# A change to a kernel

A Trainium2 kernel in raw Bass. Each change is traced through the code before it is run; then its result is given, and at the end why.

## The inputs

From the reference program:

~~~python
kernel_name = 'mk_gnn_ffn_d2_gnn_r8_62f190'
~~~

The reference program's inputs, by name, type and shape:

~~~text
x: float32 [6250, 256]
src: int32 [100000]
dst: int32 [100000]
edge_attr_256: float32 [100000, 256]
L0_gnn_W_f: float32 [256, 128]
L0_gnn_a_src_f: float32 [4, 32]
L0_gnn_a_dst_f: float32 [4, 32]
L0_gnn_b_f: float32 [128]
L0_gnn_W_b: float32 [256, 128]
L0_gnn_a_src_b: float32 [4, 32]
L0_gnn_a_dst_b: float32 [4, 32]
L0_gnn_b_b: float32 [128]
L0_gnn_W_fuse: float32 [256, 256]
L0_gnn_b_fuse: float32 [256]
L0_gnn_gamma: float32 [256]
L0_gnn_beta: float32 [256]
L0_gnn_run_mean: float32 [256]
L0_gnn_run_var: float32 [256]
L0_ffn_Wg: float32 [256, 8]
L0_ffn_bg: float32 [8]
L0_ffn_W1: float32 [8, 256, 512]
L0_ffn_b1: float32 [8, 512]
L0_ffn_W2: float32 [8, 512, 256]
L0_ffn_b2: float32 [8, 256]
L1_gnn_Wq: float32 [256, 256]
L1_gnn_bq: float32 [256]
L1_gnn_Wk: float32 [256, 256]
L1_gnn_bk: float32 [256]
L1_gnn_Wv: float32 [256, 256]
L1_gnn_bv: float32 [256]
L1_gnn_We: float32 [256, 256]
L1_gnn_Ws: float32 [256, 256]
L1_gnn_bs: float32 [256]
L1_ffn_W_fx: float32 [256, 512]
L1_ffn_b_fx: float32 [512]
L1_ffn_W_x: float32 [256, 512]
L1_ffn_b_x: float32 [512]
L1_ffn_W_slice: float32 [64, 64]
L1_ffn_b_slice: float32 [64]
L1_ffn_W_q: float32 [64, 64]
L1_ffn_W_k: float32 [64, 64]
L1_ffn_W_v: float32 [64, 64]
L1_ffn_W_out: float32 [512, 256]
L1_ffn_b_out: float32 [256]
L1_ffn_temperature: float32 [1, 8, 1, 1]
~~~

## The kernel

This version passes the check below. Parts that the changes do not touch are left out, as marked.

~~~python
import concourse.bass as bass
from concourse import mybir
from contextlib import ExitStack
FP32 = mybir.dt.float32
BF16 = mybir.dt.bfloat16
I32 = mybir.dt.int32
ALU = mybir.AluOpType
ACT = mybir.ActivationFunctionType
AX = mybir.AxisListType
P = 128
N, D = 6250, 256
E = 100000
NI = -(-N // P)
NG, GT = 7, 7
assert NG * GT == NI
B = 8
T = 784
EP = P * T
NBLK = T // B
LO = 64
# ... lines 21 to 26 left out
LN_EPS = BN_EPS = 1e-5
EXP = 8
HID = 512
PARTS = (2, 3, 2)
# ... lines 31 to 35 left out
class Chip:
    def semaphores(self, phase, prefix):
        made = []
        def semaphore(name):
            made.append(self.nc.alloc_semaphore(prefix + name))
# ... lines 41 to 50 left out
def row_bcast(v, lo, n):
    return v[lo:lo + n].rearrange("(a n) -> a n", a=1).to_broadcast([P, n])
# ... lines 53 to 59 left out
    c.nc.vector.tensor_scalar(w["rstd"][:, 0:n], w["mv"][:, 0:n, 1], LN_EPS, None, ALU.add).then_inc(sqrt_in, 1)
# ... lines 61 to 63 left out
def over_groups(eng, prepare, step):
    prepare(0, 0)
    with eng.Fori(0, NG // 2) as i:
        for par in range(2):
            step(i * 2 + par, par, True)
    step(NG - 1, 0, False)
def turns(g, par, k):
    return (g // 2 + 1) * k if isinstance(g, int) else (g - par) * (k // 2) + k
# ... lines 72 to 79 left out
    tt, ts = c.nc.vector.tensor_tensor, c.nc.vector.tensor_scalar
# ... lines 81 to 96 left out
def count_targets(c):
    nc, A = c.nc, c.A
    U = 2
    key, rec = c.key, c.rec
    with ExitStack() as s:
        sb = lambda n, shape, dt=FP32: s.enter_context(nc.sbuf_tensor(n, shape, dt))
        oh = sb("s_oh", [P, U, P, B], BF16)
        ol = sb("s_ol", [P, U, LO, B], BF16)
        base = sb("s_base", [P, LO])
        full = (P - 1) * T
        with ExitStack() as s1:
            sb1 = lambda n, shape, dt=FP32: s1.enter_context(nc.sbuf_tensor(n, shape, dt))
# ... lines 109 to 204 left out
                def count(n):
                    if n >= U:
                        v.wait_ge(used, n - U + 1)
                    one_hots(c, oh[:, n % U, :, :], ol[:, n % U, :, :], n * B, 0).then_inc(made, 1)
# ... lines 209 to 266 left out
                def count(n):
                    pe.wait_ge(made, n + 1)
                    for j in range(B):
                        last = nc.tensor.matmul(psH[:, 0:LO], oh[:, n % U, :, j], ol[:, n % U, :, j], start=False, stop=False)
                    last.then_inc(used, 1)
# ... lines 272 to 286 left out
                def turn(g):
                    for n in range(g * GT, (g + 1) * GT):
                        pe.wait_ge(xr, n + 1)
                        if n >= 2:
                            pe.wait_ge(tc, n - 1)
                        for k in range(2):
                            last = nc.tensor.transpose(psT[n % 2][:, k * P:(k + 1) * P], xln[:, n % GT, k * P:(k + 1) * P], c.ident[:])
                        last.then_inc(tr, 1)
# ... lines 295 to 351 left out
        def rank_pass(k, rec_out):
            with ExitStack() as s2:
                sb2 = lambda n, shape, dt=FP32: s2.enter_context(nc.sbuf_tensor(f"s{k}_{n}", shape, dt))
# ... lines 355 to 486 left out
    tt = c.nc.vector.tensor_tensor
# ... lines 488 to 496 left out
        last = tt(large, lo, hi, ALU.max)
# ... lines 498 to 504 left out
        last = tt(turned(j, n - j), trim(lo), trim(hi), ALU.max)
# ... lines 506 to 514 left out
        last = exchange(c, v, cur, other, k, 1 << e)
# ... lines 516 to 521 left out
        sb = lambda n, shape, dt=FP32: s.enter_context(nc.sbuf_tensor(f"a0_{n}", shape, dt))
        sem = c.semaphores(s, "a0_")
# ... lines 524 to 554 left out
def graph_passes(c):
    nc, A = c.nc, c.A
    U, G, HH = 2, 16, 4
# ... lines 558 to 561 left out
    with ExitStack() as s:
        sb = lambda n, shape, dt=FP32: s.enter_context(nc.sbuf_tensor(f"g_{n}", shape, dt))
        sem = c.semaphores(s, "g_")
# ... lines 565 to 578 left out
        hist, tmp, base = sb("hist", [P, LO]), sb("tmp", [P, LO]), sb("base", [P, LO])
# ... lines 580 to 583 left out
        made, taken, hd, hc, off, bd, places, rows_done, rows_turned, cols_done, cols_turned, sorted_ = (sem(n) for n in (
            "made", "taken", "hd", "hc", "off", "bd", "places", "rows_done", "rows_turned", "cols_done", "cols_turned",
            "sorted"))
# ... lines 587 to 593 left out
        HB, FIRST, TURNS = 6, 18, 27
# ... lines 595 to 863 left out
    nc, A = c.nc, c.A
    U = 2
    with ExitStack() as s:
        sb = lambda n, shape, dt=FP32: s.enter_context(nc.sbuf_tensor("o_" + n, shape, dt))
        sem = c.semaphores(s, "o_")
        idx, rows = sb("idx", [P, U, B, 4], I32), sb("rows", [P, U, B, D])
        staged, so0, so1, g0, g1, free = (sem(n) for n in ("staged", "so0", "so1", "g0", "g1", "free"))
        so, got = [so0, so1], [g0, g1]
# ... lines 872 to 896 left out
def edge_pass(c):
    nc, A = c.nc, c.A
# ... lines 899 to 901 left out
    with ExitStack() as s:
        sb = lambda n, shape, dt=FP32: s.enter_context(nc.sbuf_tensor(f"e1_{n}", shape, dt))
        sem = c.semaphores(s, "e1_")
        pb = lambda n: s.enter_context(nc.psum_tensor(f"e1_{n}", [P, 512], FP32))
# ... lines 906 to 909 left out
        psT = [pb(f"psT{n}") for n in range(4)]
# ... lines 911 to 914 left out
        wv, before = sb("wv", [P, B, D]), sb("before", [P, D])
        st = sb("st", [P, U, B, SW])
        ld, gq0, gq1, eg0, eg1, used, exd, cwd, dnd, std, so0, so1, free, dump, tp, tcp, ep, ed = (
            sem(n) for n in ("ld", "gq0", "gq1", "eg0", "eg1", "used", "exd", "cwd", "dnd", "std", "so0",
                             "so1", "free", "dump", "tp", "tcp", "ep", "ed"))
# ... lines 920 to 1086 left out
        def _(pe):
            pe.wait_ge(ld, 16)
            with pe.Fori(0, NBLK // U) as i:
                for u in range(U):
                    blk = i * U + u
                    pe.wait_ge(eg[u], (i + 1) * 32)
                    def turn(m):
                        for j in range(2):
                            for k in range(2):
                                o = (2 * j + k) * P
                                last = nc.tensor.transpose(psT[m][:, o:o + P], ea[:, u, 2 * m + j, k * P:(k + 1) * P],
                                                           c.ident[:])
                        last.then_inc(tp, 1)
# ... lines 1100 to 1114 left out
def join_tails(c, layer, other_loads=None):
# ... lines 1116 to 1119 left out
    with ExitStack() as s:
        sb = lambda n, shape, dt=FP32: s.enter_context(nc.sbuf_tensor(f"j{layer}_{n}", shape, dt))
        sem = c.semaphores(s, f"j{layer}_")
        pb = lambda n: s.enter_context(nc.psum_tensor(f"j{layer}_{n}", [P, 512], FP32))
        nxt = sb("nxt", [P, nd], I32)
        last, opened, key, first, before = (sb(n, [P, nd]) for n in ("last", "open", "key", "first", "before"))
# ... lines 1126 to 1131 left out
        both, part = sb("both", [P, 2, nd, hd]), sb("part", [P, nd, wd + hd])
# ... lines 1133 to 1137 left out
        psG = [pb("psG0"), pb("psG1")]
        nz, nl, kd, kr, mr, xd, fd, sd, gd = (sem(n) for n in ("nz", "nl", "kd", "kr", "mr", "xd", "fd", "sd", "gd"))
# ... lines 1140 to 1264 left out
def combine_directions(c):
    nc, A = c.nc, c.A
    HH, ROW = 4, P + 8
    with ExitStack() as s:
        sb = lambda n, shape, dt=FP32: s.enter_context(nc.sbuf_tensor(f"c0_{n}", shape, dt))
        sem = c.semaphores(s, "c0_")
        pb = lambda n: s.enter_context(nc.psum_tensor(f"c0_{n}", [P, 512], FP32))
# ... lines 1272 to 1275 left out
        num, tmp = sb("num", [P, 2, GT, D]), sb("tmp", [P, GT, D])
        cT = sb("cT", [P, 2, GT * P])
# ... lines 1278 to 1290 stand in the diff
                sp.dma_start(endn[:, d, :], c.ends[d][1][0:NI * P].rearrange("(p i) -> p i", i=NI)).then_inc(ends_in, 16)
            def load_own(g, par):
                for d, tab in enumerate((c.t1, c.t2)):
                    sp.dma_start(own[:, par, d, :, :],
                                 tab.rearrange("(p i) w -> p (i w)", i=NI)[:, g * (GT * TW):(g + 1) * (GT * TW)]).then_inc(own_in[par], 16)
            load_own(0, 0)
            sp.dma_start(wf[:], A["L0_gnn_W_fuse"].rearrange("(k p) n -> p k n", p=P)).then_inc(ld, 16)
            for tile, name in ((bfuse, "b_fuse"), (mean, "run_mean"), (var, "run_var"), (gamma, "gamma"), (beta, "beta")):
                sp.dma_start(tile[:], row_bcast(A["L0_gnn_" + name], 0, D)).then_inc(ld, 16)
            with nc.allow_non_contiguous_dma("one word per partition"):
# ... lines 1301 to 1312 stand in the diff
                    pool.wait_ge(used, g - 1)
                c.alone(pool)
                for d in range(2):
                    for j in range(GT):
                        pool.indirect_dma_start(rows[:, g % 2, d, j, :], None, c.state0[d][0:EP + 1, :],
                                                bass.IndirectOffsetOnAxis(ap=endn[:, d, g * GT + j:g * GT + j + 1], axis=0)
                                                ).then_inc(got[g % 2], 16)
# ... lines 1320 to 1326 stand in the diff
            tt(bfuse[:], bfuse[:], mean[:], ALU.subtract)
            v.drain()
# ... lines 1329 to 1333 left out
            tt(beta[:], beta[:], bfuse[:], ALU.add)
            v.wait_ge(shift, 1)
            v.drain()
            tt(beta[:], beta[:], psF[0][:, 0:D], ALU.add).then_inc(shifted, 1)
# ... lines 1338 to 1345 stand in the diff
                v.drain()
                tt(top[:], best, eself[:], ALU.max)
                v.drain()
                tt(xa[:, 0], best, top[:], ALU.subtract)
                tt(xa[:, 1], eself[:], top[:], ALU.subtract).then_inc(xd, 1)
# ... lines 1351 to 1364 left out
                for d in range(2):
                    tt(hk(num_[:, :, d * P:(d + 1) * P]), hk(r[:, d, :, 0:P]), by(0, d), ALU.mult)
                    tt(hk(tmp[:, :, d * P:(d + 1) * P]), hk(o[:, d, :, 0:P]), by(1, d), ALU.mult)
                v.drain()
                v.sem_inc(used, 1)
                tt(num_, num_, tmp[:], ALU.add).then_inc(catd, 1)
            def fuse(g):
# ... lines 1372 to 1403 stand in the diff
            for k in range(2):
                last = nc.tensor.matmul(psF[0][:, 0:D], bcol[:, k:k + 1].to_broadcast([P, P]), wf[:, k, :],
# ... lines 1406 to 1428 stand in the diff
    layernorm_stats(c, v, w, lambda j: c.x[:, bass.ds((g * GT + j) * D, D)], GT, vin, root, g + 1)
    for j in range(GT):
        c.nc.vector.tensor_scalar(xln[:, j, 0:D], c.x[:, bass.ds((g * GT + j) * D, D)], w["mv"][:, j, 0:1],
                                  w["rstd"][:, j:j + 1], ALU.subtract, ALU.mult).then_inc(xr, 1)
# ... lines 1433 to 1447 left out
def experts(c):
    nc, A = c.nc, c.A
    HC = HID // P
    NT, R3 = TILES[-1], 3
    with ExitStack() as s:
# ... lines 1453 to 1465 stand in the diff
        hT = part(9 * D, 2 * HID).rearrange("p (u k n) -> p u k n", u=2, k=HC)
# ... lines 1467 to 1477 stand in the diff
        top, both = sb("top", [P, max(PARTS) * GT]), sb("both", [P, max(PARTS) * GT])
        cnt, tilef, begin, base = (sb(n, [P, EXP]) for n in ("cnt", "tilef", "begin", "base"))
        tilei = sb("tilei", [P, EXP], I32)
        count_up = sb("count_up", [P, NT])
        cmp = sb("cmp", [P, NT, EXP])
        which = sb("which", [P, NT])
# ... lines 1484 to 1491 stand in the diff
        lx, st = [sem(f"lx{r}") for r in range(R3)], [sem(f"st{r}") for r in range(R3)]
        block = s.enter_context(nc.Block())
        col = lambda i: c.x[:, i * D:(i + 1) * D]
        first_col = [sum(PARTS[:n]) * GT for n in range(len(PARTS) + 1)]
        part_of_tile = lambda t: max(n for n in range(len(PARTS)) if TILES[n] <= t)
        at_slot = lambda i, k: bass.IndirectOffsetOnAxis(ap=slot[:, i, k:k + 1], axis=0)
        tile_rows = lambda a, t: a[part_of_tile(t)][(t - TILES[part_of_tile(t)]) * P:(t - TILES[part_of_tile(t)] + 1) * P, :]
        part_of_col = lambda i: max(n for n in range(len(PARTS)) if first_col[n] <= i)
# ... lines 1500 to 1510 stand in the diff
                sp.dma_start(b2[:, e * D:(e + 1) * D], A["L0_ffn_b2"][e:e + 1, :].to_broadcast([P, D])).then_inc(ldw, 16)
            def load(t):
                n = part_of_tile(t)
                if t == TILES[n]:
                    for r in range(4):
                        sp.wait_ge(sc[r], 32 * of_ring(first_col[n + 1], r, 4))
                if t >= R3:
                    sp.wait_ge(xtd, t - R3 + 1)
                sp.dma_start(rows_in[:, t % R3, :], tile_rows(c.xs, t)).then_inc(lx[t % R3], 16)
# ... lines 1520 to 1527 stand in the diff
                if t + 2 < NT:
# ... lines 1529 to 1531 left out
            for r in range(R3):
# ... lines 1533 to 1547 stand in the diff
                for k in range(2):
                    pool.indirect_dma_start(c.xs[part_of_col(i)], at_slot(i, k), placed[:, i % 4, :], None).then_inc(sc[i % 4], 16)
            for n in range(len(PARTS)):
# ... lines 1551 to 1553 left out
                for i in range(first_col[n], first_col[n + 1]):
# ... lines 1555 to 1557 left out
                    for k in range(2):
                        pool.indirect_dma_start(got[:, i % 4, k, :], None, c.ys[n], at_slot(i, k)).then_inc(fg[i % 4], 16)
# ... lines 1560 to 1601 stand in the diff
                v.drain()
                nc.vector.tensor_tensor_scan(flat(pref[n]), flat(again[n]), flat(mask[n]), 0.0, ALU.mult, ALU.add)
                v.drain()
                copy(cnt[:], pref[n][:, :, k - 1]).then_inc(cd, 1)
# ... lines 1606 to 1638 left out
            def place(i):
                if i >= 4:
                    v.wait_ge(sc[i % 4], 32 * (i // 4))
                ts(placed[:, i % 4, :], col(i), mv[:, i, 0:1], rstd[:, i:i + 1], ALU.subtract, ALU.mult).then_inc(rowr, 1)
            def finish(i):
                v.wait_ge(fg[i % 4], 32 * (i // 4 + 1))
# ... lines 1645 to 1675 stand in the diff
                if t < NT:
                    expert[t] = v.value_load(table[0:1, t:t + 1], min_val=0, max_val=EXP - 1)
# ... lines 1678 to 1691 left out
                for n in range(len(PARTS) - 1):
                    i = first_col[n] + t - TILES[n + 1] - 6
                    if first_col[n] <= i < first_col[n + 1]:
                        finish(i)
            for i in range(first_col[-2], NI):
                finish(i)
# ... lines 1698 to 1712 stand in the diff
                    nc.scalar.activation(hid[:, t % 2, :], hid[:, t % 2, :], ACT.Gelu).then_inc(gl, 1)
                if t >= 1:
# ... lines 1715 to 1717 left out
                    nc.scalar.activation(hT[:, (t - 1) % 2, :, :].rearrange("p k n -> p (k n)"), psHT[(t - 1) % 2][:, :],
                                         ACT.Copy).then_inc(htc, 1)
# ... lines 1720 to 1749 stand in the diff
                if t >= 2:
                    pe.wait_ge(xtc, t - 1)
# ... lines 1752 to 1758 stand in the diff
            for t in range(NT + 2):
                if t < NT:
                    expert[t] = pe.value_load(table[0:1, t:t + 1], min_val=0, max_val=EXP - 1)
# ... lines 1762 to 1786 left out
def layer1_tables(c):
    nc, A = c.nc, c.A
    with ExitStack() as s:
        sb = lambda n, shape, dt=FP32: s.enter_context(nc.sbuf_tensor("q_" + n, shape, dt))
        sem = c.semaphores(s, "q_")
        pb = lambda n: s.enter_context(nc.psum_tensor("q_" + n, [P, 512], FP32))
        wall, ball = sb("w", [P, 2, 4 * D]), sb("b", [P, 4 * D])
        w = {"stats": sb("st", [P, GT, 6]), "mv": sb("mv", [P, GT, 2]), "rstd": sb("rs", [P, GT])}
        xln, xT = sb("xln", [P, GT, D]), sb("xT", [P, 2, 2, GT * P])
        start, slots = sb("start", [P, NI], I32), sb("slots", [P, 2, NI], I32)
        some, rank, zeros, ids = (sb(n, [P, NI]) for n in ("some", "rank", "zeros", "ids"))
# ... lines 1798 to 1800 left out
        psT = [pb("psT0"), pb("psT1")]
        psO = [[pb(f"psO{r}{n}") for n in range(2)] for r in range(2)]
        ld, vin, root, xr, tr, tc, mm, od, rows, st0, st1 = (sem(n) for n in (
# ... lines 1804 to 1819 left out
            def step(g, par, ahead):
                sp.wait_ge(rows, g + 1)
                sp.dma_start(c.kv.rearrange("(p i) w -> p (i w)", i=NI)[:, bass.ds(g * (2 * GT * D), 2 * GT * D)],
                             kvrow[:, par]).then_inc(st[par], 16)
# ... lines 1824 to 1879 left out
            def step(g, par, ahead):
                if ahead:
                    v.wait_ge(tr, (g + 1) * GT)
                    prepare(g + 1, 1 - par)
                v.wait_ge(st[par], turns(g, par, 16))
                v.wait_ge(q_free, g + 1)
                for j in range(GT):
                    v.wait_ge(mm, g * GT + j + 1)
                    o = psO[j % 2]
                    tt(qrow[:, par, j, :], o[0][:, 0:D], ball[:, 0:D], ALU.add)
                    tt(kvrow[:, par, j, 0:D], o[0][:, D:2 * D], ball[:, D:2 * D], ALU.add)
                    tt(kvrow[:, par, j, D:2 * D], o[1][:, 0:D], ball[:, 2 * D:3 * D], ALU.add)
                    tt(srow[:, j, :], o[1][:, D:2 * D], ball[:, 3 * D:4 * D], ALU.add).then_inc(od, 1)
                v.drain()
                nc.vector.tensor_scalar(qrow[:, par], qrow[:, par], float(C) ** -0.5, None, ALU.mult).then_inc(rows, 1)
                xg = c.x[:, bass.ds(g * (GT * D), GT * D)]
                tt(xg, xg, srow[:].rearrange("p i d -> p (i d)"), ALU.add)
                v.drain()
            over_groups(v, prepare, step)
        @block.scalar
        def _(act):
            def root_of(g, par):
                act.wait_ge(vin, g + 1)
                nc.scalar.activation(w["rstd"][:], w["rstd"][:], ACT.Sqrt).then_inc(root, 1)
                for j in range(GT):
                    act.wait_ge(tr, g * GT + j + 1)
                    nc.scalar.activation(xT[:, par, :, j * P:(j + 1) * P],
                                         psT[j % 2][:, 0:2 * P].rearrange("p (k n) -> p k n", k=2), ACT.Copy).then_inc(tc, 1)
            over_groups(act, root_of, lambda g, par, ahead: root_of(g + 1, 1 - par) if ahead else None)
        @block.tensor
        def _(pe):
# ... lines 1911 to 1914 left out
            def turn(g, j):
                pe.wait_ge(xr, g * GT + j + 1)
                if j >= 2:
                    pe.wait_ge(tc, g * GT + j - 1)
                for k in range(2):
                    last = nc.tensor.transpose(psT[j % 2][:, k * P:(k + 1) * P], xln[:, j, k * P:(k + 1) * P], c.ident[:])
                last.then_inc(tr, 1)
# ... lines 1922 to 1924 left out
            def step(g, par, ahead):
                pe.wait_ge(tc, (g + 1) * GT)
                for j in range(GT):
                    pe.wait_ge(od, g * GT + j + (1 if j else 2))
                    for n in range(2):
                        for k in range(2):
                            last = nc.tensor.matmul(psO[j % 2][n][:, :], xT[:, par, k, j * P:(j + 1) * P],
                                                    wall[:, k, n * 512:(n + 1) * 512], start=(k == 0), stop=(k == 1))
                    last.then_inc(mm, 1)
                    if ahead and j:
                        turn(g + 1, j - 1)
                if ahead:
                    turn(g + 1, GT - 1)
            pe.sem_inc(od, 2)
            over_groups(pe, prepare, step)
def reload_edges(c):
    nc = c.nc
    with ExitStack() as s:
        sb = lambda n, shape, dt=FP32: s.enter_context(nc.sbuf_tensor("r_" + n, shape, dt))
        sem = c.semaphores(s, "r_")
        opens, zeros, count = (sb(n, [P, T]) for n in ("opens", "zeros", "count"))
        prev, tot, offs = sb("prev", [P, 1], I32), sb("tot", [P, 1]), sb("offs", [P, 1])
        psN = s.enter_context(nc.psum_tensor("r_psN", [P, 512], FP32))
        rl, prev_set, counted, summed = (sem(n) for n in ("ld", "prev_set", "counted", "summed"))
# ... lines 1949 to 1983 left out
def slice_attention(c):
    nc, A = c.nc, c.A
    ones = D
    XW = D + 1
    with ExitStack() as s:
        sb = lambda n, shape, dt=FP32: s.enter_context(nc.sbuf_tensor("f_" + n, shape, dt))
        sem = c.semaphores(s, "f_")
# ... lines 1991 to 1998 left out
        ld = sem("ld")
# ... lines 2000 to 2015 left out
        with ExitStack() as s1:
# ... lines 2017 to 2019 left out
            t1, t1c, w1 = (sem(n) for n in ("t1", "t1c", "w1"))
# ... lines 2021 to 2063 left out
        w = {"stats": sb("st", [P, GT, 6]), "mv": sb("mv", [P, GT, 2]), "rstd": sb("rs", [P, GT])}
        xln, xT = sb("xln", [P, 2, GT, XW]), sb("xT", [P, 2, GT * P])
        real = sb("real", [P, NI])
        sums = sb("sums", [P, SQ, XW])
        with ExitStack() as s2:
            sb2 = lambda n, shape, dt=FP32: s2.enter_context(nc.sbuf_tensor("f2_" + n, shape, dt))
# ... lines 2070 to 2073 left out
            pb2 = lambda n: s2.enter_context(nc.psum_tensor("f2_" + n, [P, 512], FP32))
            psT = [pb2("psT0"), pb2("psT1")]
# ... lines 2076 to 2088 left out
                def step(g, par, ahead):
                    sp.wait_ge(wrc, (g + 1) * GT)
                    sp.dma_start(c.wT[:, bass.ds(g * (SQ * GT * P), SQ * GT * P)], wtT[:, par]).then_inc(st[par], 16)
# ... lines 2092 to 2139 left out
                def step(g, par, ahead):
                    if ahead:
                        receive(g + 1, 1 - par)
                        v.wait_ge(acc, g + 1)
                        normalize_group(c, v, w, xln[:, 1 - par], g + 1, vin, root, xr)
                    v.wait_ge(exd, g + 1)
                    nc.vector.tensor_reduce(dn[:], wt[:, par].rearrange("p i (h g) -> p i h g", g=SG), AX.X, ALU.add)
                    v.drain()
                    nc.vector.reciprocal(dn[:], dn[:])
                    v.drain()
                    tt(dn[:], dn[:], real[:, bass.ds(g * GT, GT)].unsqueeze(2).to_broadcast([P, GT, SH]), ALU.mult)
                    v.drain()
                    tt(hg(wt[:, par]), hg(wt[:, par]), ih(dn[:]), ALU.mult).then_inc(wd, 1)
                    if ahead:
                        logits(g + 1, 1 - par)
# ... lines 2155 to 2160 left out
            def _(act):
                def exps(g, par):
                    act.wait_ge(ex, g + 1)
                    nc.scalar.activation(flat(wt[:, par]), flat(wt[:, par]), ACT.Exp).then_inc(exd, 1)
# ... lines 2165 to 2167 left out
                def step(g, par, ahead):
                    if ahead:
                        root_and_copies(c, act, w, g + 1, vin, root, tr, tc, psT, xT)
                    act.wait_ge(st[par], turns(g, par, 16))
                    for j in range(GT):
                        act.wait_ge(wr, g * GT + j + 1)
                        nc.scalar.activation(wtT[:, par, :, j * P:(j + 1) * P],
                                             psT[j % 2][:, :].rearrange("p (q n) -> p q n", q=SQ), ACT.Copy).then_inc(wrc, 1)
                    if ahead:
                        exps(g + 1, 1 - par)
                over_groups(act, prepare, step)
            @block.tensor
            def _(pe):
                mm = nc.tensor.matmul
# ... lines 2182 to 2194 left out
                def step(g, par, ahead):
                    if ahead:
                        prepare(g + 1, 1 - par)
                    pe.wait_ge(wd, g + 1)
                    for j in range(GT):
                        if j >= 2:
                            pe.wait_ge(wrc, g * GT + j - 1)
                        for q in range(SQ):
                            last = nc.tensor.transpose(psT[j % 2][:, q * P:(q + 1) * P], wt[:, par, j, q * P:(q + 1) * P], c.ident[:])
                        last.then_inc(wr, 1)
                        for q in range(SQ):
                            last = mm(psS[q][:, 0:XW], wt[:, par, j, q * P:(q + 1) * P], xln[:, par, j, :], start=False, stop=False)
                    last.then_inc(acc, 1)
                    pe.wait_ge(wrc, (g + 1) * GT)
# ... lines 2209 to 2213 left out
        with ExitStack() as s3:
# ... lines 2215 to 2227 left out
            mv, step, back, fin = (sem("3" + n) for n in ("mv", "step", "back", "fin"))
# ... lines 2229 to 2242 left out
            def _(pe):
                mm, turn = nc.tensor.matmul, nc.tensor.transpose
# ... lines 2245 to 2328 left out
        with ExitStack() as s4:
# ... lines 2330 to 2332 left out
            lw = [lw0, lw1]
# ... lines 2334 to 2372 left out
            def _(v):
                tt = nc.vector.tensor_tensor
                for g in range(NG):
# ... lines 2376 to 2378 left out
                    for j in range(GT):
                        v.wait_ge(mmd, g * GT + j + 1)
                        xj = c.x[:, (g * GT + j) * D:(g * GT + j + 1) * D]
                        tt(xj, psO[j][:, 0:D], xj, ALU.add).then_inc(od, 1)
def build(nc, A, out):
    c = Chip()
    c.nc, c.A, c.out = nc, A, out
# ... lines 2386 to 2396 left out
    with ExitStack() as s:
        sb = lambda n, shape, dt=FP32: s.enter_context(nc.sbuf_tensor(n, shape, dt))
        c.x = sb("x", [P, NI * D])
        c.ident, c.tri, c.triT, c.cols = (sb(n, [P, P]) for n in ("ident", "tri", "triT", "cols"))
# ... lines 2401 to 2411 left out
        target_logits(c)
# ... lines 2413 to 2420 stand in the diff
        c.rec, c.sep, c.same = se("rec1", [P, T, 4], I32), se("sep1", [P, T]), se("same1", [P, T])
# ... lines 2422 to 2452 left out
~~~

## The check

Each version is built for the chip and then run in the instruction-level simulator with its race detector on. The run must end, and the outputs must be finite and agree with the reference within bounds. A version can fail by a data race, a semaphore race, a deadlock, NaN or inf, wrong values, a read of memory that it has not written, or a refusal by the build. The simulator fills memory that was never written with NaN and refuses most reads of bytes that still belong to an earlier tile.

## Change 1, to the kernel above

~~~diff
--- before.py
+++ after.py
@@ -1278,13 +1278,24 @@
         wf, bcol = sb("wf", [P, 2, D]), sb("bcol", [P, 2])
         mean, var, gamma, beta, bfuse = (sb(n, [P, D]) for n in ("mean", "var", "gamma", "beta", "bfuse"))
         psT = [pb("psT0"), pb("psT1")]
-        psF = [pb(f"psF{n}") for n in range(GT - 1)]
+        psF = [pb(f"psF{n}") for n in range(GT - 2)]
+        psG = pb("psG")
+        zln, zT, zstats = sb("zln", [P, GT, D]), sb("zT", [P, 2, GT * P]), sb("zstats", [P, GT, 6])
+        wg, bg, lower = sb("wg", [P, 2, EXP]), sb("bg", [P, EXP]), sb("lower", [P, EXP, EXP])
+        gate, rank = sb("gate", [P, GT, EXP]), sb("rank", [P, GT, EXP])
+        gt, eq = sb("gt", [P, GT, EXP, EXP]), sb("eq", [P, GT, EXP, EXP])
         ends_in, ld, var_in, var_out, ready, shift, shifted = (sem(n) for n in (
             "ends_in", "ld", "var_in", "var_out", "ready", "shift", "shifted"))
+        w1_in = sem("w1_in")
         got, own_in = [sem("got0"), sem("got1")], [sem("own0"), sem("own1")]
         used, xd, fd, catd, tr, tc, mm, fs = (sem(n) for n in ("used", "xd", "fd", "catd", "tr", "tc", "mm", "fs"))
+        zin, zroot, zready, ztr, ztc, gated, chosen, lower_made = (sem(n) for n in (
+            "zin", "zroot", "zready", "ztr", "ztc", "gated", "chosen", "lower_made"))
         block = s.enter_context(nc.Block())
-        home = lambda j: psF[j % (GT - 1)][:, 0:D]
+        home = lambda g, j: psF[(g * GT + j) % (GT - 2)][:, 0:D]
+        part_of = lambda g: max(k for k in range(len(PARTS)) if sum(PARTS[:k]) <= g)
+        turns_before = lambda g: (2 * g - 1) * GT if g else 0
+        row_turns = lambda g: turns_before(g + 1) + (GT if g + 1 < NG else 0)
         @block.sync
         def _(sp):
             for d in range(2):
@@ -1301,12 +1312,22 @@
                 for k, name in enumerate(("L0_gnn_b_f", "L0_gnn_b_b")):
                     sp.dma_start(bcol[:, k:k + 1], A[name].rearrange("(p a) -> p a", a=1)).then_inc(ld, 16)
             load_own(1, 1)
+            sp.dma_start(wg[:], A["L0_ffn_Wg"].rearrange("(k p) n -> p k n", p=P)).then_inc(ld, 16)
+            sp.dma_start(bg[:], row_bcast(A["L0_ffn_bg"], 0, EXP)).then_inc(ld, 16)
+            for e in range(EXP):
+                sp.dma_start(c.w1[:, e * 2 * HID:(e + 1) * 2 * HID].rearrange("p (k n) -> p k n", k=2),
+                             A["L0_ffn_W1"][e].rearrange("(k p) n -> p k n", p=P)).then_inc(w1_in, 16)
             for g in range(2, NG):
                 sp.wait_ge(used, g - 1)
                 load_own(g, g % 2)
             sp.wait_ge(own_in[0], 32 * (NG // 2 + 1))
+            sp.wait_ge(w1_in, 16 * EXP)
         @block.gpsimd
         def _(pool):
+            nc.gpsimd.memset(lower[:], 1.0)
+            pool.drain()
+            nc.gpsimd.affine_select(out=lower[:], in_=lower[:], compare_op=ALU.is_gt, fill=0.0, base=0,
+                                    pattern=[[1, EXP], [-1, EXP]], channel_multiplier=0).then_inc(lower_made, 1)
             pool.wait_ge(ends_in, 32)
             for g in range(NG):
                 if g >= 2:
@@ -1320,7 +1341,7 @@
         @block.vector
         def _(v):
             tt, ts = nc.vector.tensor_tensor, nc.vector.tensor_scalar
-            v.wait_ge(ld, 128)
+            v.wait_ge(ld, 160)
             ts(var[:], var[:], BN_EPS, None, ALU.add).then_inc(var_in, 1)
             v.wait_ge(var_out, 1)
             nc.vector.reciprocal(var[:], var[:])
@@ -1338,8 +1359,8 @@
             def weigh(g, par):
                 r, o, num_ = rows[:, par], own[:, par], num[:, par]
                 best = r[:, :, :, ROW - HH:ROW]
-                v.wait_ge(got[par], turns(g, par, 2 * GT * 16))
-                v.wait_ge(own_in[par], turns(g, par, 32))
+                v.wait_ge(got[par], 2 * GT * 16 * (g // 2 + 1))
+                v.wait_ge(own_in[par], 32 * (g // 2 + 1))
                 tt(eself[:], o[:, :, :, P:P + HH], o[:, :, :, P + HH:TW], ALU.add)
                 v.drain()
                 nc.vector.scalar_tensor_tensor(out=eself[:], in0=eself[:], scalar=0.2, in1=eself[:], op0=ALU.mult, op1=ALU.max)
@@ -1372,32 +1393,87 @@
                 v.drain()
                 for j in range(GT):
                     v.wait_ge(mm, g * GT + j + 1)
-                    xj = c.x[:, bass.ds((g * GT + j) * D, D)]
-                    tt(tmp[:, j, :], home(j), beta[:], ALU.add).then_inc(fs, 1)
+                    xj = c.x[:, (g * GT + j) * D:(g * GT + j + 1) * D]
+                    tt(tmp[:, j, :], home(g, j), beta[:], ALU.add).then_inc(fs, 1)
                     v.drain()
                     nc.vector.scalar_tensor_tensor(out=xj, in0=tmp[:, j, :], scalar=0.0, in1=xj, op0=ALU.max, op1=ALU.add)
-            def step(g, par, ahead):
-                if ahead:
-                    weigh(g + 1, 1 - par)
+                v.drain()
+            def normalize(g):
+                js = range(g * GT, (g + 1) * GT)
+                for i in js:
+                    nc.vector.bn_stats(zstats[:, i - g * GT, :], c.x[:, i * D:(i + 1) * D])
+                v.drain()
+                for i in js:
+                    nc.vector.bn_aggr(c.mv[:, i, :], zstats[:, i - g * GT, :])
+                v.drain()
+                ts(c.rstd[:, g * GT:(g + 1) * GT], c.mv[:, g * GT:(g + 1) * GT, 1], LN_EPS, None, ALU.add).then_inc(zin, 1)
+            def normalized(g):
+                v.wait_ge(zroot, g + 1)
+                nc.vector.reciprocal(c.rstd[:, g * GT:(g + 1) * GT], c.rstd[:, g * GT:(g + 1) * GT])
+                if g:
+                    v.wait_ge(ztr, g * GT)
+                v.drain()
+                for i in range(g * GT, (g + 1) * GT):
+                    ts(zln[:, i - g * GT, :], c.x[:, i * D:(i + 1) * D], c.mv[:, i, 0:1], c.rstd[:, i:i + 1],
+                       ALU.subtract, ALU.mult).then_inc(zready, 1)
+            def choose(g):
+                n = part_of(g)
+                o = (g - sum(PARTS[:n])) * GT
+                v.wait_ge(gated, g + 1)
+                tt(gate[:], psG[:, 0:GT * EXP].rearrange("p (i e) -> p i e", e=EXP),
+                   bg[:].unsqueeze(1).to_broadcast([P, GT, EXP]), ALU.add).then_inc(chosen, 1)
+                v.drain()
+                gj = gate[:].unsqueeze(2).to_broadcast([P, GT, EXP, EXP])
+                gi = gate[:].unsqueeze(3).to_broadcast([P, GT, EXP, EXP])
+                tt(gt[:], gj, gi, ALU.is_gt)
+                tt(eq[:], gj, gi, ALU.is_equal)
+                v.drain()
+                tt(eq[:], eq[:], lower[:].unsqueeze(1).to_broadcast([P, GT, EXP, EXP]), ALU.mult)
+                v.drain()
+                tt(gt[:], gt[:], eq[:], ALU.add)
+                v.drain()
+                nc.vector.tensor_reduce(rank[:], gt[:], AX.X, ALU.add)
+                v.drain()
+                ts(c.mask[n][:, :, o:o + GT].rearrange("p e i -> p i e"), rank[:], 1.5, None, ALU.is_lt)
+            v.wait_ge(lower_made, 1)
+            weigh(0, 0)
+            for g in range(NG):
+                if g + 1 < NG:
+                    weigh(g + 1, (g + 1) % 2)
                 fuse(g)
-            over_groups(v, weigh, step)
+                normalize(g)
+                if g:
+                    choose(g - 1)
+                normalized(g)
+            choose(NG - 1)
             v.drain()
         @block.scalar
         def _(act):
             act.wait_ge(var_in, 1)
             nc.scalar.activation(var[:], var[:], ACT.Sqrt).then_inc(var_out, 1)
-            def exps(g, par):
+            def exps(g):
                 act.wait_ge(xd, g + 1)
                 nc.scalar.activation(xa[:].rearrange("p a b i h -> p (a b i h)"),
                                      xa[:].rearrange("p a b i h -> p (a b i h)"), ACT.Exp).then_inc(fd, 1)
-            def step(g, par, ahead):
-                if ahead:
-                    exps(g + 1, 1 - par)
+            def root_of(g):
+                act.wait_ge(zin, g + 1)
+                nc.scalar.activation(c.rstd[:, g * GT:(g + 1) * GT], c.rstd[:, g * GT:(g + 1) * GT], ACT.Sqrt).then_inc(zroot, 1)
+            def turned_rows(g):
+                for j in range(GT):
+                    act.wait_ge(ztr, g * GT + j + 1)
+                    nc.scalar.activation(zT[:, :, j * P:(j + 1) * P], psT[(row_turns(g) + j) % 2][:, 0:2 * P].rearrange("p (k n) -> p k n", k=2), ACT.Copy).then_inc(ztc, 1)
+            exps(0)
+            for g in range(NG):
+                if g + 1 < NG:
+                    exps(g + 1)
                 for j in range(GT):
                     act.wait_ge(tr, g * GT + j + 1)
-                    nc.scalar.activation(cT[:, :, j * P:(j + 1) * P],
-                                         psT[j % 2][:, 0:2 * P].rearrange("p (k n) -> p k n", k=2), ACT.Copy).then_inc(tc, 1)
-            over_groups(act, exps, step)
+                    nc.scalar.activation(cT[:, :, j * P:(j + 1) * P], psT[(turns_before(g) + j) % 2][:, 0:2 * P]
+                                         .rearrange("p (k n) -> p k n", k=2), ACT.Copy).then_inc(tc, 1)
+                if g:
+                    turned_rows(g - 1)
+                root_of(g)
+            turned_rows(NG - 1)
         @block.tensor
         def _(pe):
             pe.wait_ge(ready, 1)
@@ -1406,23 +1482,67 @@
                                         start=(k == 0), stop=(k == 1))
             last.then_inc(shift, 1)
             pe.wait_ge(shifted, 1)
-            pe.sem_inc(fs, GT)
-            def step(g, par, ahead):
+            def freed(number):
+                early, late = number
+                if early:
+                    pe.wait_ge(tc, early)
+                if late:
+                    pe.wait_ge(ztc, late)
+            def copies_before(n):
+                early = late = 0
+                for g in range(NG):
+                    for kind in ("num", "z"):
+                        if kind == "z" and g == 0:
+                            continue
+                        count = min(GT, max(0, n - early - late))
+                        if kind == "num":
+                            early += count
+                        else:
+                            late += count
+                return early, n - early
+            def turn_sums(g):
                 pe.wait_ge(catd, g + 1)
                 for j in range(GT):
-                    if j >= 2:
-                        pe.wait_ge(tc, g * GT + j - 1)
+                    n = turns_before(g) + j
+                    if n >= 2:
+                        freed(copies_before(n - 1))
                     for k in range(2):
-                        last = nc.tensor.transpose(psT[j % 2][:, k * P:(k + 1) * P], num[:, par, j, k * P:(k + 1) * P], c.ident[:])
+                        last = nc.tensor.transpose(psT[n % 2][:, k * P:(k + 1) * P], num[:, g % 2, j, k * P:(k + 1) * P], c.ident[:])
                     last.then_inc(tr, 1)
+            def fuse(g):
                 for j in range(GT):
                     pe.wait_ge(tc, g * GT + j + 1)
-                    pe.wait_ge(fs, g * GT + (GT if j == 0 else j + 1 if j < GT - 1 else GT + 1))
+                    if g * GT + j >= GT - 2:
+                        pe.wait_ge(fs, g * GT + j - (GT - 2) + 1)
                     for k in range(2):
-                        last = nc.tensor.matmul(home(j), cT[:, k, j * P:(j + 1) * P], wf[:, k, :],
+                        last = nc.tensor.matmul(home(g, j), cT[:, k, j * P:(j + 1) * P], wf[:, k, :],
                                                 start=(k == 0), stop=(k == 1))
                     last.then_inc(mm, 1)
-            over_groups(pe, lambda g, par: None, step)
+            def turn_rows(g):
+                for j in range(GT):
+                    n = row_turns(g) + j
+                    pe.wait_ge(zready, g * GT + j + 1)
+                    freed(copies_before(n - 1))
+                    for k in range(2):
+                        last = nc.tensor.transpose(psT[n % 2][:, k * P:(k + 1) * P], zln[:, j, k * P:(k + 1) * P], c.ident[:])
+                    last.then_inc(ztr, 1)
+            def gates(g):
+                pe.wait_ge(ztc, (g + 1) * GT)
+                if g:
+                    pe.wait_ge(chosen, g)
+                for j in range(GT):
+                    for k in range(2):
+                        last = nc.tensor.matmul(psG[:, j * EXP:(j + 1) * EXP], zT[:, k, j * P:(j + 1) * P], wg[:, k, :],
+                                                start=(k == 0), stop=(k == 1))
+                last.then_inc(gated, 1)
+            for g in range(NG):
+                turn_sums(g)
+                fuse(g)
+                if g:
+                    turn_rows(g - 1)
+                    gates(g - 1)
+            turn_rows(NG - 1)
+            gates(NG - 1)
 def ones_row(c):
     return c.one[0:1, 0:1].to_broadcast([1, P])
 def normalize_group(c, v, w, xln, g, vin, root, xr):
@@ -1453,13 +1573,10 @@
         sb = lambda n, shape, dt=FP32: s.enter_context(nc.sbuf_tensor("m_" + n, shape, dt))
         sem = c.semaphores(s, "m_")
         pb = lambda n: s.enter_context(nc.psum_tensor("m_" + n, [P, 512], FP32))
-        w1, w2 = sb("w1", [P, EXP * 2 * HID]), sb("w2", [P, EXP * HC * D])
+        w1, w2 = c.w1, sb("w2", [P, EXP * HC * D])
         b1, b2 = sb("b1", [P, EXP * HID]), sb("b2", [P, EXP * D])
-        wg, bg = sb("wg", [P, 2, EXP]), sb("bg", [P, EXP])
         work = sb("work", [P, 2 * 2 * GT * D])
         part = lambda lo, n: work[:, lo:lo + n]
-        xln = part(0, 2 * GT * D).rearrange("p (u j d) -> p u j d", u=2, j=GT)
-        xTr = part(2 * GT * D, 2 * GT * D).rearrange("p (u k n) -> p u k n", u=2, k=2)
         rows_in = part(0, R3 * D).rearrange("p (r d) -> p r d", r=R3)
         xT = part(3 * D, 2 * D).rearrange("p (u k n) -> p u k n", u=2, k=2)
         hid = part(5 * D, 2 * HID).rearrange("p (u n) -> p u n", u=2)
@@ -1467,11 +1584,7 @@
         rows_out = part(13 * D, R3 * D).rearrange("p (r d) -> p r d", r=R3)
         got = part(16 * D, 8 * D).rearrange("p (r k d) -> p r k d", r=4, k=2)
         placed = sb("placed", [P, 4, D])
-        stats, mv, rstd = sb("stats", [P, GT, 6]), sb("mv", [P, NI, 2]), sb("rstd", [P, NI])
-        gate, rank = sb("gate", [P, GT, EXP]), sb("rank", [P, GT, EXP])
-        gt, eq = sb("gt", [P, GT, EXP, EXP]), sb("eq", [P, GT, EXP, EXP])
-        lower = sb("lower", [P, EXP, EXP])
-        mask = [sb(f"mask{n}", [P, EXP, k * GT]) for n, k in enumerate(PARTS)]
+        mv, rstd, mask = c.mv, c.rstd, c.mask
         pref = [sb(f"pref{n}", [P, EXP, k * GT]) for n, k in enumerate(PARTS)]
         again = [sb(f"again{n}", [P, EXP, k * GT]) for n, k in enumerate(PARTS)]
         val = sb("val", [P, EXP, max(PARTS) * GT])
@@ -1484,8 +1597,7 @@
         table = sb("table", [P, NT], I32)
         slot = sb("slot", [P, NI, 2], I32)
         psX, psH, psHT, psY = ([pb(f"ps{n}{k}") for k in range(2)] for n in ("X", "H", "HT", "Y"))
-        ld, ldw, lw, vin, root, xr, tr, tc, gd, md, cd, off, ready, rowr = (sem(n) for n in (
-            "ld", "ldw", "lw", "vin", "root", "xr", "tr", "tc", "gd", "md", "cd", "off", "ready", "rowr"))
+        ldw, lw, cd, off, ready, rowr = (sem(n) for n in ("ldw", "lw", "cd", "off", "ready", "rowr"))
         xtd, xtc, hd, hb, gl, htd, htc, yd, yb, fu = (sem(n) for n in (
             "xtd", "xtc", "hd", "hb", "gl", "htd", "htc", "yd", "yb", "fu"))
         sc, fg = [sem(f"sc{r}") for r in range(4)], [sem(f"fg{r}") for r in range(4)]
@@ -1500,11 +1612,7 @@
         of_ring = lambda n, r, size: len(range(r, n, size))
         @block.sync
         def _(sp):
-            sp.dma_start(wg[:], A["L0_ffn_Wg"].rearrange("(k p) n -> p k n", p=P)).then_inc(ld, 16)
-            sp.dma_start(bg[:], row_bcast(A["L0_ffn_bg"], 0, EXP)).then_inc(ld, 16)
             for e in range(EXP):
-                sp.dma_start(w1[:, e * 2 * HID:(e + 1) * 2 * HID].rearrange("p (k n) -> p k n", k=2),
-                             A["L0_ffn_W1"][e].rearrange("(k p) n -> p k n", p=P)).then_inc(ldw, 16)
                 sp.dma_start(w2[:, e * HC * D:(e + 1) * HC * D].rearrange("p (k n) -> p k n", k=HC),
                              A["L0_ffn_W2"][e].rearrange("(k p) n -> p k n", p=P)).then_inc(ldw, 16)
                 sp.dma_start(b1[:, e * HID:(e + 1) * HID], A["L0_ffn_b1"][e:e + 1, :].to_broadcast([P, HID])).then_inc(ldw, 16)
@@ -1520,8 +1628,7 @@
             def store(t):
                 sp.wait_ge(yb, t + 1)
                 sp.dma_start(tile_rows(c.ys, t), rows_out[:, t % R3, :]).then_inc(st[t % R3], 16)
-            sp.wait_ge(ldw, 64 * EXP)
-            sp.wait_ge(md, NG)
+            sp.wait_ge(ldw, 48 * EXP)
             load(0)
             load(1)
             for t in range(NT + 3):
@@ -1533,15 +1640,12 @@
                 sp.wait_ge(st[r], 16 * of_ring(NT, r, R3))
         @block.gpsimd
         def _(pool):
-            nc.gpsimd.memset(lower[:], 1.0)
             nc.gpsimd.iota(count_up[:], [[1, NT]], base=0, channel_multiplier=0, allow_small_or_imprecise_dtypes=True)
             for n in range(len(PARTS)):
                 nc.gpsimd.memset(again[n][:], 1.0)
             pool.drain()
             for n in range(len(PARTS)):
-                nc.gpsimd.memset(again[n][:, :, 0:1], 0.0)
-            nc.gpsimd.affine_select(out=lower[:], in_=lower[:], compare_op=ALU.is_gt, fill=0.0, base=0,
-                                    pattern=[[1, EXP], [-1, EXP]], channel_multiplier=0).then_inc(lw, 1)
+                nc.gpsimd.memset(again[n][:, :, 0:1], 0.0).then_inc(lw, 1)
             for i in range(NI):
                 pool.wait_ge(rowr, i + 1)
                 c.alone(pool)
@@ -1560,42 +1664,6 @@
         @block.vector
         def _(v):
             tt, ts, copy = nc.vector.tensor_tensor, nc.vector.tensor_scalar, nc.vector.tensor_copy
-            def normalize(g):
-                js = range(g * GT, (g + 1) * GT)
-                for j in js:
-                    nc.vector.bn_stats(stats[:, j - g * GT, :], col(j))
-                v.drain()
-                for j in js:
-                    nc.vector.bn_aggr(mv[:, j, :], stats[:, j - g * GT, :])
-                v.drain()
-                ts(rstd[:, g * GT:(g + 1) * GT], mv[:, g * GT:(g + 1) * GT, 1], LN_EPS, None, ALU.add).then_inc(vin, 1)
-                v.wait_ge(root, g + 1)
-                nc.vector.reciprocal(rstd[:, g * GT:(g + 1) * GT], rstd[:, g * GT:(g + 1) * GT])
-                if g >= 2:
-                    v.wait_ge(tr, (g - 1) * GT)
-                v.drain()
-                for j in js:
-                    ts(xln[:, g % 2, j - g * GT, :], col(j), mv[:, j, 0:1], rstd[:, j:j + 1],
-                       ALU.subtract, ALU.mult).then_inc(xr, 1)
-            def choose(g):
-                n = max(k for k in range(len(PARTS)) if first_col[k] <= g * GT)
-                o = g * GT - first_col[n]
-                v.wait_ge(gd, g + 1)
-                tt(gate[:], psY[g % 2][:, 0:GT * EXP].rearrange("p (i e) -> p i e", e=EXP),
-                   bg[:].unsqueeze(1).to_broadcast([P, GT, EXP]), ALU.add)
-                v.drain()
-                gj = gate[:].unsqueeze(2).to_broadcast([P, GT, EXP, EXP])
-                gi = gate[:].unsqueeze(3).to_broadcast([P, GT, EXP, EXP])
-                tt(gt[:], gj, gi, ALU.is_gt)
-                tt(eq[:], gj, gi, ALU.is_equal)
-                v.drain()
-                tt(eq[:], eq[:], lower[:].unsqueeze(1).to_broadcast([P, GT, EXP, EXP]), ALU.mult)
-                v.drain()
-                tt(gt[:], gt[:], eq[:], ALU.add)
-                v.drain()
-                nc.vector.tensor_reduce(rank[:], gt[:], AX.X, ALU.add)
-                v.drain()
-                ts(mask[n][:, :, o:o + GT].rearrange("p e i -> p i e"), rank[:], 1.5, None, ALU.is_lt).then_inc(md, 1)
             def slots(n):
                 k, tiles = PARTS[n] * GT, TILES[n + 1] - TILES[n]
                 flat = lambda a: a[:].rearrange("p e i -> p (e i)")
@@ -1645,31 +1713,23 @@
                 tt(col(i), got[:, i % 4, 0, :], col(i), ALU.add)
                 v.drain()
                 tt(col(i), got[:, i % 4, 1, :], col(i), ALU.add).then_inc(fu, 1)
-            v.wait_ge(lw, 1)
-            v.wait_ge(ld, 32)
-            normalize(0)
-            normalize(1)
-            choose(0)
-            normalize(2)
-            choose(1)
+            v.wait_ge(lw, len(PARTS))
             slots(0)
-            for g in range(3, NG):
-                for i in range(3 * (g - 3), 3 * (g - 2)):
-                    place(i)
-                normalize(g)
-                choose(g - 1)
-            for i in range(3 * (NG - 3), first_col[1]):
+            for i in range(4):
                 place(i)
-            choose(NG - 1)
             for n in range(1, len(PARTS)):
                 slots(n)
+                for i in range(4 * n, 4 * n + 4):
+                    place(i)
+            for i in range(4 * len(PARTS), first_col[1]):
+                place(i)
             expert = {}
             def turned_rows(t):
                 v.wait_ge(xtd, t + 1)
                 if t >= 2:
                     v.wait_ge(hd, t - 1)
                 copy(xT[:, t % 2, :, :].rearrange("p k n -> p (k n)"), psX[t % 2][:, 0:D]).then_inc(xtc, 1)
-            v.wait_ge(ldw, 64 * EXP)
+            v.wait_ge(ldw, 48 * EXP)
             v.wait_ge(ready, len(PARTS))
             turned_rows(0)
             for t in range(NT + 2):
@@ -1698,15 +1758,6 @@
             v.drain()
         @block.scalar
         def _(act):
-            for g in range(NG):
-                act.wait_ge(vin, g + 1)
-                nc.scalar.activation(rstd[:, g * GT:(g + 1) * GT], rstd[:, g * GT:(g + 1) * GT], ACT.Sqrt).then_inc(root, 1)
-                if g >= 2:
-                    act.wait_ge(gd, g - 1)
-                for j in range(GT):
-                    act.wait_ge(tr, g * GT + j + 1)
-                    nc.scalar.activation(xTr[:, g % 2, :, j * P:(j + 1) * P],
-                                         psX[j % 2][:, 0:2 * P].rearrange("p (k n) -> p k n", k=2), ACT.Copy).then_inc(tc, 1)
             for t in range(NT + 1):
                 if t < NT:
                     act.wait_ge(hb, t + 1)
@@ -1720,30 +1771,11 @@
         @block.tensor
         def _(pe):
             mm, turn = nc.tensor.matmul, nc.tensor.transpose
-            pe.wait_ge(ld, 32)
             def count(n):
                 pe.wait_ge(cd, n + 1)
                 mm(psHT[0][:, 0:EXP], c.triT[:], cnt[:], start=True, stop=True)
                 mm(psHT[0][:, EXP:2 * EXP], c.one[:, 0:1].to_broadcast([P, P]), cnt[:], start=True, stop=True).then_inc(off, 1)
-            for g in range(NG):
-                for j in range(GT):
-                    pe.wait_ge(xr, g * GT + j + 1)
-                    if g * GT + j >= 2:
-                        pe.wait_ge(tc, g * GT + j - 1)
-                    for k in range(2):
-                        last = turn(psX[j % 2][:, k * P:(k + 1) * P], xln[:, g % 2, j, k * P:(k + 1) * P], c.ident[:])
-                    last.then_inc(tr, 1)
-                pe.wait_ge(tc, (g + 1) * GT)
-                if g >= 2:
-                    pe.wait_ge(md, g - 1)
-                for j in range(GT):
-                    for k in range(2):
-                        last = mm(psY[g % 2][:, j * EXP:(j + 1) * EXP], xTr[:, g % 2, k, j * P:(j + 1) * P], wg[:, k, :],
-                                  start=(k == 0), stop=(k == 1))
-                last.then_inc(gd, 1)
-                if g == 2:
-                    count(0)
-            for n in range(1, len(PARTS)):
+            for n in range(len(PARTS)):
                 count(n)
             def turn_rows(t):
                 pe.wait_ge(lx[t % R3], 16 * (t // R3 + 1))
@@ -1752,7 +1784,7 @@
                 for k in range(2):
                     last = turn(psX[t % 2][:, k * P:(k + 1) * P], rows_in[:, t % R3, k * P:(k + 1) * P], c.ident[:])
                 last.then_inc(xtd, 1)
-            pe.wait_ge(ldw, 64 * EXP)
+            pe.wait_ge(ldw, 48 * EXP)
             pe.wait_ge(ready, len(PARTS))
             expert = {}
             turn_rows(0)
@@ -2413,8 +2445,12 @@
         graph_passes(c)
         join_tails(c, 0)
         edges.close()
-        combine_directions(c)
-        experts(c)
+        with ExitStack() as chosen:
+            sx = lambda n, shape: chosen.enter_context(nc.sbuf_tensor("x_" + n, shape, FP32))
+            c.w1, c.mv, c.rstd = sx("w1", [P, EXP * 2 * HID]), sx("mv", [P, NI, 2]), sx("rstd", [P, NI])
+            c.mask = [sx(f"mask{n}", [P, EXP, k * GT]) for n, k in enumerate(PARTS)]
+            combine_directions(c)
+            experts(c)
         layer1_tables(c)
         edges = s.enter_context(ExitStack())
         se = lambda n, shape, dt=FP32: edges.enter_context(nc.sbuf_tensor(n, shape, dt))
~~~

### Trace

1. Hunks in order.
   - `combine_directions` tiles: `psF` goes from 6 to 5 banks and `psG` is added. New SBUF tiles are `zln, zT, zstats, wg, bg, lower, gate, rank, gt, eq`. Nine semaphores are added, and `home` now takes `(g, j)`.
   - sync: `wg`, `bg` on `ld`; eight `c.w1` loads on `w1_in`, with a final wait of 128.
   - gpsimd: builds `lower`, increments `lower_made`.
   - vector: `ld` 160, integer group loop, `normalize`, `choose`, `normalized`.
   - scalar: `root_of`, `turned_rows`. tensor: `freed`, `turn_rows`, `gates`.
   - `experts`: gating removed, `c.w1/c.mv/c.rstd/c.mask` used, `ldw` 64→48 per expert, `lw` 1→3, placement order redone.
   - `build`: `x_` tiles span both phases.

2. PSUM total. `psT` 2 + `psF` 5 + `psG` 1 = 8 banks, the same as 2 + 6 before. The Trainium skill (PSUM) gives 8 banks per partition, so it fits.

3. SBUF in `combine_directions`. `x_` tiles: 32768 + 392 + 196 + 1568 = 34924 B. New local tiles: 7168 + 7168 + 168 + 64 + 32 + 256 + 224 + 224 + 1792 + 1792 = 18888 B. `c.x` is 50176 B and the four constants 2048 B. The older tiles that are printed (`num`, `tmp`, `cT`, `wf`, the five rows) come to about 36 KB. `rows` and `own` have hidden declarations, but their uses give about 15 KB each. The sum is near 174 KB, well below about 208 KB; small hidden tiles do not threaten that. `experts` only loses tiles, and `got` ends at 24·D in a `work` of 28·D.

4. Load counts. `ld`: `wf` 1, five rows, two `bcol`, `wg`, `bg` = 10 × 16 = 160. The tensor queue starts behind `ready`, whose increment is in left-out lines. `pe.wait_ge(shifted, 1)` is printed, and the vector queue raises it after its 160 wait, so `wg` has landed. `w1_in` is 8 × 16 = 128, waited on by sync before the block ends. In `experts`, `w2, b1, b2` give 3 × 16 × 8 = 384 = `48 * EXP`.

5. Does the `psF` ring hold without `pe.sem_inc(fs, GT)`? Global index i = 7g + j uses bank i % 5. Indices 0 to 4 do not wait. i = 5 reuses bank 0 and waits `fs >= 1`, raised by the read of i = 0. i = 7 (g=1, j=0) uses bank 2 and waits 3, the read of i = 2. i = 48 uses bank 3 and waits 44, the read of i = 43. Bank 0's earlier use for the shift ends with `shifted`, which the tensor queue waits on. No overlap.

6. Does the shared `psT` numbering agree on both engines? `turns_before` gives 0, 7, 21, 35, 49, 63, 77. `row_turns(0)` = 7 + 7 = 14, so rows 0 take 14..20 and sums 2 start at 21. `row_turns(5)` = 77 + 7 = 84..90, and `row_turns(6)` = 91 + 0 = 91..97. The tensor order is sums 0, sums 1, rows 0, sums 2, ..., sums 6, rows 5, rows 6. The scalar queue copies in that same order with the same parity.

7. `copies_before(n - 1)` must cover the copy of turn n−2.
   - n = 2: early 1, `tc >= 1`.
   - n = 14: n−1 = 13, early 7 + 6 = 13, `tc >= 13`.
   - n = 16: 15 copies, early 14, late 1, so `ztc >= 1`, the copy of turn 14.
   - n = 21: 20 copies, `tc >= 14`, `ztc >= 6`, the copy of turn 19.
   - n = 97: 96 copies; the walk yields early 49, and `n - early` gives late 47, so the fifth copy of rows 6 (turn 95) is done.

   Each wait names one engine's increments only.

8. `zT` and `cT` have one buffer each. Can `turned_rows(g)` overwrite `zT` under `gates(g-1)`? The copy waits `ztr >= g*GT + j + 1`, raised by a transpose issued after the matmuls of `gates(g-1)`. The Trainium skill (TensorE) says matmuls start and complete in program order, and only LDWEIGHTS is pulled ahead, so that increment proves the reads are over. `cT` is covered likewise by `tr` of the next group.

9. `zln`: `normalized(g)` waits `ztr >= g*GT`, all transposes of g−1, before overwriting. `num[(g+1) % 2]` was last read by `turn_sums(g-1)`; the vector queue passed `mm >= g*GT` in `fuse(g-1)`, and those matmuls follow the transposes.

10. `psG`: `gates(g)` waits `chosen >= g`, raised by the only read of group g−1. `choose(g)` waits `gated >= g+1`. Within a bank each column group finishes k = 0, 1 before the next start, so clearing the bits harms nothing.

11. Deadlock check.
    - Group 0: vector does `weigh(0)`, `weigh(1)`, `fuse(0)`, `normalize(0)`, then waits `zroot 1`. Scalar does `exps(0)`, `exps(1)`, seven copies, `root_of(0)`. Tensor does sums 0 and fuse 0. It closes.
    - Group 3: tensor does sums 3 (`catd 4` from `weigh(3)` in trip 2), fuse 3, rows 2 (`zready 21` from trip 2), and `gates(2)`, which waits `chosen 2` from trip 2. Vector's `choose(2)` needs `gated 3`; scalar supplies `turned_rows(2)` before `root_of(3)`, so it is not stuck behind `zin`.
    - Last: `normalized(6)` raises `zready` to 49, then rows 6, `turned_rows(6)`, `gates(6)` with `chosen 6` from trip 6, then `choose(6)`.

12. Vector hazards. `fuse` now ends in `v.drain()` before `bn_stats` reads `c.x`. Drains separate `zstats`, `c.mv` and the `ts` on `c.rstd`. After `zroot`, the reciprocal is drained before use. In `choose`, each dependent pair has a drain. `rank` is read last by the mask write, and the next `rank` write is several drains later. `lower` is behind `lower_made`, and its memset and `affine_select` have `pool.drain()` between them.

13. Mask slots: `part_of` gives 0,0,1,1,1,2,2, with `o` = 0,7,0,7,14,0,7. All columns of every mask are written. The final `v.drain()` and the phase end precede the reads in `slots`.

14. `experts` order. `lw` reaches 3 from three memsets, after a drain covering `iota`. `slots` opens with `v.drain()`. Placement runs 0..3, 4..7, 8..11, 12..13, i.e. all of `range(14)` once, as with the removed 3-per-group loops. `place(4)` waits `sc[0] >= 32`; the pool queue is free to scatter after `rowr 1`. `slots(0)` still sits directly before `place(0)`. `count(n)` waits `cd n+1` in turn. The lost `md` wait on sync guarded `rows_in` against `xln` in `work`, which no longer exists. The lost `psX`/`psY` uses leave those banks untouched before the tiles.

15. The integer waits in `weigh`: 2·7·16·(g//2+1) and 32·(g//2+1) match fourteen gathers and two loads per parity turn; `turns` gives the same for integers. The left-out middle of `weigh` takes `g` as an integer, which `prepare(0, 0)` already did.

16. No fault was found. The riskiest access is the shared `psT` ring; `freed(copies_before(n - 1))` closes it. Next is single-buffered `zT`, closed by in-order matmul completion behind `ztr`. The forecast is a pass, with residual risk in left-out lines.

Verdict before the run: it passes the check (chance of passing: 86 in 100).

### Result

The version passed the check. It also gave the right result on a Trainium2 chip.

## Why change 1 passed

A near version failed with a data race:

~~~text
PsumBankConflict: PSUM bank conflict (core 0): Activation READ(c0_psT1) and the earlier PE WRITE(c0_psT1) both use PSUM bank 1, partitions 0-31, and nothing orders them: the earlier instruction is PE instruction #2279 and engine Activation is only synchronized with PE instructions through #2275.
Prior Instruction I-15844 :  PE Matmult out=[dt.float32@c0_psT1_set+128:[[512, 128], [1, 128]]] in=[dt.float32@ident_set:[[128, 128], [1, 128]], dt.float32@c0_zln_set+640:[[1792, 128], [1, 128]]] start_tensor_calc=True stop_tensor_calc=True is_transpose=True tile_size=(128, 128) tile_position=(0, 0)  update:S[c0_ztr]++1
[cut]
~~~

From that version to this one:

~~~diff
--- before.py
+++ after.py
@@ -1500,5 +1500,5 @@
                         else:
                             late += count
-                return early, late
+                return early, n - early
             def turn_sums(g):
                 pe.wait_ge(catd, g + 1)
~~~

The tightest place is the end of the shared `psT` ring. `turn_rows(6)` uses turns 91 to 97, but the loop in `copies_before` counts only seven groups of `num` and six of `z`: 49 + 42 = 91 copies. Past 91, `late` stays at 42. `return early, n - early` carries on instead. Turn 93 calls `copies_before(92)`, gets 49 and 43, and so waits for the copy of turn 91 before it writes the same bank.

The near version returned `early, late`, so turn 93 waited only `ztc >= 42`, already met by rows 5. Its message fits: the operand `c0_zln_set+640` is 2·256 + 128, so j = 2, k = 1, and n = 91 + 2 = 93, which is odd and lands in `psT1`. The Activation read is likely the copy of turn 91, after its wait on `ztr`; the message names the bank but not that read's turn.

The rule: a transpose may enter a bank only after the copy out of its turn two earlier. It comes from the ring in the code. The Trainium skill (PSUM) adds that a TensorE write and a ScalarE access to one bank and quadrant at once raise `PSUM_COLLISION`.

The trace in hindsight. The forecast was right. Step 7 decided it: at n = 97 it took "early 49, and `n - early` gives late 47", and 47 = 42 + 5 is the fifth copy of rows 6. It did not remark that the walk alone stops at 91, which is the fault of the near version. Step 3 rested on hidden declarations for `rows`, `own` and smaller tiles; the build and run settle the space doubt. Step 15 rested on the left-out middle of `weigh`. The pass also settles for the simulator the ring in step 5 and the wait order in step 11; the chip gave the right result as well.

To carry over. When a helper computes wait targets for a bank ring shared by two interleaved streams, evaluate it for the final turns, where its loop may count fewer turns than are issued, and check that the target still covers the copy of the turn two earlier.
